# A change to a kernel

A Trainium2 kernel in raw Bass. Each change is traced through the code before it is run; then its result is given, and at the end why.

## The inputs

From the reference program:

~~~python
kernel_name = 'mk_gnn_resnorm_d4_gnn_r16_a76f2f'
~~~

The reference program's inputs, by name, type and shape:

~~~text
x: float32 [6250, 256]
src: int32 [100000]
dst: int32 [100000]
edge_attr_128: float32 [100000, 128]
edge_weight: float32 [100000]
L0_gnn_W: float32 [256, 256]
L0_gnn_b: float32 [256]
L1_gnn_W1: float32 [256, 256]
L1_gnn_b1: float32 [256]
L1_gnn_W2: float32 [256, 256]
L1_gnn_b2: float32 [256]
L1_gnn_eps: float32 []
L1_gnn_gamma: float32 [256]
L1_gnn_beta: float32 [256]
L2_gnn_eps: float32 [1]
L2_gnn_W1: float32 [256, 256]
L2_gnn_b1: float32 [256]
L2_gnn_g1: float32 [256]
L2_gnn_be1: float32 [256]
L2_gnn_W2: float32 [256, 256]
L2_gnn_b2: float32 [256]
L2_gnn_g2: float32 [256]
L2_gnn_be2: float32 [256]
L3_gnn_w_W: float32 [256, 256]
L3_gnn_w_b: float32 [256]
L3_gnn_ew_W: float32 [128, 256]
L3_gnn_ew_b: float32 [256]
L3_gnn_a_W: float32 [768, 1]
L3_gnn_a_b: float32 [1]
~~~

## The kernel

This version passes the check below. Parts that the changes do not touch are left out, as marked.

~~~python
from contextlib import ExitStack
import concourse.bass as bass
from concourse import mybir
P = 128
ALU = mybir.AluOpType
ACT = mybir.ActivationFunctionType
F32 = mybir.dt.float32
I32 = mybir.dt.int32
BF16 = mybir.dt.bfloat16
U8 = mybir.dt.uint8
AX_X = mybir.AxisListType.X
N_NODES = 6250
N_EDGES = 100000
D = 256
D_EDGE = 128
KC = D // P
# ... lines 17 to 53 left out
EC = 4
ES = SC * SG // EC
AR = 4
# ... lines 57 to 75 left out
def wait(eng, sem, n):
    if not isinstance(n, int) or n > 0:
        eng.wait_ge(sem, n)
# ... lines 79 to 122 left out
    for i in range(RG3):
        body(i, 0, i)
    with eng.Fori(1, ITERS // RG3) as b:
        for u in range(RG3):
            body(b * RG3 + u, b, u)
    body(ITERS - 1, ITERS // RG3, 0)
def ring_group_3(b, u, k):
    return b, u * RG + k
def edge_piece(eng, n, edge_round):
    first, end = PIECES[n]
    edge_round(first)
    with eng.Fori(first + 1, end - 1) as i:
        edge_round(i)
    edge_round(end - 1, last=True)
def each_batch(body, first=0, end=NB):
    for b in range(first, end):
        body(b, b % 2, min(SB, T - b * SB))
def gnn_program(nc, a, out):
    with ExitStack() as ctx:
        def sb(name, shape, dt=F32):
            return ctx.enter_context(nc.sbuf_tensor(name, shape, dt))
        table = [nc.dram_tensor(f"table{i}", [NPAD, HW if i == 3 else D], F32).ap() for i in range(4)]
        rec_src = nc.dram_tensor("rec_src", [LIST + SPARE, 4], F32).ap()
        rec_dst = nc.dram_tensor("rec_dst", [LIST + SPARE, 2], F32).ap()
        X = sb("X", [P, T, D])
        ACC = sb("ACC", [P, T * D])
        ZT = sb("ZT", [P, T * HW])
        meta_src = sb("meta_src", [P, SLOTS, 4])
        meta_dst = sb("meta_dst", [P, SLOTS3, 2])
        tile_src = sb("tile_src", [P, SUMS + 1], I32)
        tile_dst = sb("tile_dst", [P, SUMS + 1], I32)
        reset = sb("reset", [P, SLOTS3])
        cslot = sb("cslot", [P, SLOTS3])
        sel_x = sb("sel_x", [P, P])
        unit_at = sb("unit_at", [P, 2 * (UC + 1) + UC], I32)
        unit_tile = sb("unit_tile", [P, UC])
        donor = sb("donor", [P, 2, 52], U8)
        W = sb("W", [P, 2 * KC, D])
        bc = sb("bc", [P, 3, D])
        ewW = sb("ewW", [P, D])
        xT = sb("xT", [P, 2, KC, SB * P])
        z1 = sb("z1", [P, SB * D])
        ident = sb("ident", [P, P])
        iota = sb("iota", [P, P])
        ones = sb("ones", [P, P])
        before = sb("before", [P, P])
        bias16 = sb("bias16", [P, 2, D], BF16)
        ones16 = sb("ones16", [P, P], BF16)
        col = sb("col", [P, 24])
        ends = sb("ends", [P, 3, 3, T])
        small = sb("small", [P, 6, T])
# ... lines 174 to 180 stand in the diff
        unordered = sb("unordered", [P, 2])
        seen = sb("seen", [P, 1], I32)
        token = sb("token", [P, 1])
        lane_no = sb("lane_no", [P, 1])
        att = sb("att", [P, 5, G])
        runmax = sb("runmax", [P, 2, 1 + G])
        corr = sb("corr", [P, 2, G])
        rsum = sb("rsum", [P, 2, G])
        ev = sb("ev", [P, G])
        bias = sb("bias", [P, 2, G])
        mv = sb("mv", [P, KC, 8])
        acc3 = ACC[:, :].rearrange("p (t w) -> p t w", w=D)
        accd = acc3[:, :, 0:D]
        ztf = ZT[:, 0:KC * NPAD].rearrange("p (k n) -> p k n", k=KC)
        ht = ZT[:, :].rearrange("p (t w) -> p t w", w=HW)
        o = T * HW - R * HW
        ring = ZT[:, o:].rearrange("p (s w) -> p s w", w=HW)
        o = T * HW - R3 * HW
        ring_3 = ZT[:, o:].rearrange("p (s w) -> p s w", w=HW)
        o = 0
        logit = ZT[:, o:o + G * P].rearrange("p (s e) -> p s e", e=P)
        o += G * P
        probT = ZT[:, o:o + G * P].rearrange("p (s e) -> p s e", e=P)
        assert o + G * P <= T * HW - R3 * HW
        sel = xT[:, :, :, :].rearrange("p q k n -> p q (k n)")[:, :, 0:G * P].rearrange("p b (s e) -> p b s e", e=P)
        other_out = z1[:, :].rearrange("p (q j d) -> p q j d", q=1, j=SB)
        other = z1[:, 0:G * P].rearrange("p (s e) -> p s e", e=P)
        rows_ = ZT[:, 0:15 * COLS].rearrange("p (r c) -> p r c", c=COLS)
        key = [rows_[:, 0].bitcast(I32), rows_[:, 1].bitcast(I32)]
        bucket, pos = rows_[:, 2], rows_[:, 3]
        run = [rows_[:, 4], rows_[:, 5]]
        ibuf = rows_[:, 6].bitcast(I32)
        rec_of = [rows_[:, 7].bitcast(I32), rows_[:, 8].bitcast(I32)]
        pay_src = ZT[:, 9 * COLS:13 * COLS].rearrange("p (c f) -> p c f", f=4)
        pay_dst = ZT[:, 13 * COLS:15 * COLS].rearrange("p (c f) -> p c f", f=2)
        pay = [pay_src, pay_dst]
        mask = ACC[:, 0:T * COLS // 4].bitcast(U8).rearrange("p (b c) -> p b c", b=T)
        o = T * COLS // 4
        attr = ACC[:, o:o + AR * EC * D_EDGE].rearrange("p (b c d) -> p b c d", b=AR, d=D_EDGE)
        assert o + AR * EC * D_EDGE <= T * D
        sidx = z1[:, 0:SG * SC].bitcast(I32).rearrange("p (k c) -> p k c", k=SG)
        spay = z1[:, SG * SC:3 * SG * SC].rearrange("p (k c f) -> p k c f", k=SG, f=2)
        slot_no = reset
        later, giving, of_bin, of_place = [cslot[0:T, i * 64:i * 64 + T] for i in range(4)]
        row_key, row_units = ends[:, 0, 0, :], ends[:, 0, 1, :]
        row_starts, row_whole, row_flag = [ends[:, 1, j, :] for j in range(3)]
        row_filled, row_need, row_line = [ends[:, 2, j, :] for j in range(3)]
        row_from = small[:, 3, :]
        one_hot = cslot[0:T, 0:SLOTS]
        one_hot_3 = cslot[0:T, :]
        cols = att[:, :, :].rearrange("p i g -> p (i g)")
        bins = corr[:, :, :].rearrange("p i g -> p (i g)")
        end_at = ends[:, 0, 2, :].bitcast(I32)
        Xf = X[:, :, :].rearrange("p t d -> p (t d)")
        job_xT = [None, z1[:, 0:2 * D], bc[:, 0:2, :].rearrange("p v d -> p (v d)")]
        job_z = z1[:, 2 * D:4 * D]
        stats = [cslot[:, 0:KC * n * 6].rearrange("p (k b s) -> p k b s", k=KC, b=n) for n in (NJ, NB)]
        b2_left, b2_term = ZT[:, 0:D], ZT[:, D:D + P].bitcast(BF16)
        unit_rows = [ZT[:, 0:(UC + 1) * P * f].rearrange("p (c e f) -> p c e f", e=P, f=f) for f in (4, 2)]
        assert (UC + 1) * P * 4 <= T * HW - R * HW
        flat_src = meta_src[:, :, :].rearrange("p s f -> p (s f)")
        wsum = flat_src[:, 0:SLOTS3 + 1]
        past_3 = flat_src[0:T, 1024:1024 + SLOTS3]
# ... lines 244 to 254 stand in the diff
        meta = [meta_src, meta_dst, meta_src, meta_dst]
        value_3 = tile_dst[:, 0:SLOTS3].bitcast(F32)
        bin_tile = [tile[:, 0:SUMS].rearrange("p (b i) -> p b i", i=BIN + 1) for tile in (tile_src, tile_dst)]
        table_at = [flat_dst[:, 400:400 + SUMS], z1[:, 128:128 + SUMS]]
        def job_norms(n):
            o = 24 if n == 2 else 0
            return ends[:, 1, :, :].rearrange("p i t -> p (i t)")[:, o:o + 24].rearrange("p (j s) -> p j s", j=2)
        def norms(n):
            o = 160 + (2 * SB * 12 if n == 2 else 0)
            return cslot[:, o:o + 2 * SB * 12].rearrange("p (q j s) -> p q j s", q=2, j=SB)
        EWB, A3, B1, L2B1, G1, BE1, L2B2, G2, BE2 = range(0, 18, 2)
        EPS1, EPS2, AB = 18, 19, 20
        ps = ctx.enter_context(nc.psum_tensor("ps", [P, 8, 512], F32))
        psf = ps[:, :, :].rearrange("p b c -> p (b c)")
        lane_x = [ends[:, 0, n, :] for n in range(2)]
        node_no = ps[:, 7, 0:P]
        cross_sum = ps[:, 6, 0:D]
# ... lines 272 to 277 stand in the diff
            return (7 if c == UC else c), 0
        def list_3(c, i):
            n = min(P, SLOTS3 - c * P)
            return ps[:, (0, 1, 2, 3, 6, 7, 0)[c], i * P:i * P + n]
        def slot_done(n, j):
            return n + (2 if j % 2 == 0 and j + 1 < G else 1)
        def att_bank(q):
            return psf[:, (4 + 2 * q) * 512:(4 + 2 * q) * 512 + G * P]
        names = """units_known pads_set list_ready list_in list_psum listed cross_ready lanes_ready chain_psum
          bin_psum bins_ready offset_psum order_known branch_chain past_psum x_head split_chain scat2_ready token2 edge_part split_ready w_ready weighed one_ready
          keys_compared start_psum placed place_psum place_known offsets_3 tables_ready bias_split job_in job_w job_step0 job_step3 acc_zeroed
          scaled mask_part run_done prefix_out ew_psum lin_ready consts
          ident_ready zeroed keys_in x_in fill_in table_in stored weights_in
          cols_in dve_chain counted prefix scanned ranked carried record_ready ends_ready
          endT_psum past_ready tile_ready wT_psum wT_ready xT_psum
          xT_sbuf z_psum z_sbuf y_psum y_used attrT_psum attrT_sbuf ez_psum pay_ready
          idx_token sel_ready summed added eps_ready
          ln_step2 ln_step3 job_step1a job_step1b job_step1c job_step0b job_step3b stats_may act_may rows_done scale_ready acc_scaled bn_in
          bn_var bn_sqrt bn_scale bn_applied back_psum back_used s1_ready h_step h_relu c_psum
          c_ready ht_ready ev_ready ne_ready mask_logit t_psum max_ready bias_ready
          corr_ready probT_ready p_psum"""
        sem = {n: ctx.enter_context(nc.semaphore(n)) for n in names.split()}
        gathered = [ctx.enter_context(nc.semaphore(f"gathered{i}")) for i in range(RG3)]
        scattered = [ctx.enter_context(nc.semaphore(f"scattered{i}")) for i in range(SG)]
        ln_var = [ctx.enter_context(nc.semaphore(f"ln_var{i}")) for i in range(5)]
        ln_ready = [ctx.enter_context(nc.semaphore(f"ln_ready{i}")) for i in range(5)]
        ln_sqrt = [ctx.enter_context(nc.semaphore(f"ln_sqrt{i}")) for i in range(5)]
        fetched = [ctx.enter_context(nc.semaphore(f"fetched{i}")) for i in range(UC + 1)]
        scattered2 = [ctx.enter_context(nc.semaphore(f"scattered2_{i}")) for i in range(SG)]
        attr_in = [ctx.enter_context(nc.semaphore(f"attr_in{i}")) for i in range(AR)]
        TABLE_IN = [16 * (NB + T * i) for i in range(4)]
        ROWS = [0, NJ, 2 * NJ, 2 * NJ + NB]
        WEIGHTS = [80, 160, 192, 256]
        XB = {0: 0, 1: NB, 2: NB + NJ, 3: NB + 2 * NJ}
        XS = {0: 0, 1: 2 * NB, 2: 2 * NB + NJ, 3: 2 * NB + 2 * NJ}
        ZB = {1: 0, 2: NJ, "2b": 2 * NJ}
        YB = {0: 0, 1: NB, 3: NB + NJ}
        JB = {1: 0, 2: NJ}
        ESTEPS = COLS // EC
        KEYS_IN = 7 * 16
        FILL_IN = 4 * 16
        def ring_filled(layer, r, k):
            n = (2 + k) % RG
            return gathered[n], r * (16 * G) + 16 * G * (layer * RING_USES[n] + 1 + (2 + k) // RG)
        def ring_slots_3(e):
            return slice(e % RG3 * G, (e % RG3 + 1) * G)
        def ring_filled_3(b, e):
            n = e % RG3
            return gathered[n], b * (RG * 16 * G) + 16 * G * (3 * RING_USES[n] + e // RG3 + 1)
        def tiles(view, b, nt):
            return view[:, b * SB:b * SB + nt] if isinstance(b, int) else view[:, bass.ds(b * SB, nt)]
        def nodes(b, n):
# ... lines 330 to 355 left out
        def _(sp):
# ... lines 357 to 364 left out
            sp.dma_start(bc[:, 0, :], a["L0_gnn_b"].rearrange("(a d) -> a d", a=1).to_broadcast([P, D])).then_inc(sem["weights_in"], 16)
            sp.dma_start(ewW[:, :], a["L3_gnn_ew_W"]).then_inc(sem["weights_in"], 16)
            aw = a["L3_gnn_a_W"].rearrange("n o -> (n o)")
            sp.dma_start(bc[:, 1, :], aw[2 * D:3 * D].rearrange("(a d) -> a d", a=1).to_broadcast([P, D])).then_inc(sem["weights_in"], 16)
            sp.dma_start(bc[:, 2, :], a["L3_gnn_ew_b"].rearrange("(a d) -> a d", a=1).to_broadcast([P, D])).then_inc(sem["weights_in"], 16)
# ... lines 370 to 373 left out
            with nc.allow_non_contiguous_dma(reason="a few hundred words, once"):
# ... lines 375 to 378 left out
                for c, v in ((EPS1, a["L1_gnn_eps"]), (EPS2, a["L2_gnn_eps"]), (AB, a["L3_gnn_a_b"])):
                    sp.dma_start(col[:, c:c + 1], v.rearrange("(a d) -> a d", a=1).to_broadcast([P, 1])).then_inc(sem["cols_in"], 16)
# ... lines 381 to 391 left out
            def load_attr(i, u0=0, u1=ES):
                for u in range(u0, u1):
                    n = i * ES + u
                    wait(sp, sem["pay_ready"], n - (AR - 1))
                    c = bass.ds(n * EC, EC)
                    sp.dma_start(attr[0:120, u % AR, :, :], rows[0:120, c, :]).then_inc(attr_in[u % AR], 16)
                    sp.dma_start(attr[120:EP, u % AR, :, :], rows[120:EP, c, :]).then_inc(attr_in[u % AR], 16)
            for n, (first, past) in enumerate(PIECES):
                load_attr(first, 0, AR)
                if n > 0:
                    each_batch(store0, ROWS_AT[n - 1], ROWS_AT[n])
                load_attr(first, AR, ES)
# ... lines 404 to 407 left out
            def load_weights(w1, w2, vectors):
# ... lines 409 to 411 left out
                for j, v in enumerate(vectors):
                    sp.dma_start(bc[:, j, :], v.rearrange("(a d) -> a d", a=1).to_broadcast([P, D])).then_inc(sem["weights_in"], 16)
# ... lines 414 to 420 left out
            sp.wait_ge(sem["pay_ready"], ESTEPS)
# ... lines 422 to 448 left out
        def _(pool):
# ... lines 450 to 490 left out
            def scatter_src(c0, c1):
                for c in range(c0, c1):
                    if c % (SC * SG) == 0 and c // (SC * SG) in BLOCKS:
                        pool.wait_ge(sem["record_ready"], BLOCKS.index(c // (SC * SG)) + 1)
                    if c % EC == 0:
                        pool.wait_ge(sem["pay_ready"], c // EC + 1)
# ... lines 497 to 507 left out
            def fetch_list_3():
# ... lines 509 to 513 left out
                for c in range(UC):
# ... lines 515 to 517 left out
                    pool.tensor_tensor(keys, keys, unit_tile[0:n, c:c + 1].to_broadcast([n, P]), ALU.subtract).then_inc(sem["lanes_ready"], 1)
# ... lines 519 to 537 left out
                for s in range(SLOTS3 if layer == 3 else SLOTS):
                    if layer < 2 and s % CH == 0:
                        pool.wait_ge(sem["listed"], layer * UC + s // CH + 1)
                    if layer == 3 and s == 0:
                        pool.wait_ge(sem["listed"], 3 * UC)
                    if s >= depth:
                        used = s - depth
                        pool.wait_ge(sem["summed"], layer * SUMS + (used + 1 if layer == 3 else used + used // BIN + 2))
                    pool.indirect_dma_start(
                        rows[:, s % depth, 0:width], None, table[layer],
                        bass.IndirectOffsetOnAxis(ap=ids[:, s, 0:1].bitcast(I32), axis=0)).then_inc(gathered[s // G % groups], 16)
            pool.wait_ge(sem["fill_in"], FILL_IN)
            scatter_src(0, COLS)
            pool.wait_ge(sem["list_in"], 16)
            with pool.If(read_order(pool) > 0):
                pool.wait_ge(sem["idx_token"], 1)
                pool.tensor_tensor(token[0:1, :], token[0:1, :], token[0:1, :], ALU.add).then_inc(sem["token2"], 1)
                scatter_dst()
                pool.wait_ge(sem["token2"], SITERS * SG + 1)
                for k in range(SG):
                    pool.wait_ge(scattered2[k], 16 * SC * SITERS)
            for k in range(SG):
                pool.wait_ge(scattered[k], 16 * COLS // SG)
            fetch_list(0, rec_src)
            gather(0)
            fetch_list(1, rec_dst)
            gather(1)
            gather(2)
            fetch_list_3()
            split_last_bias()
            gather(3)
        @block.scalar
        def _(act):
            def copy_xT(phase, used, used0):
                def body(b, q, nt):
                    wait(act, sem["xT_psum"], b + (XB[phase] + 1))
                    wait(act, sem[used], b + (used0 - 1))
                    for k in range(KC):
                        nc.scalar.copy(xT[:, q, k, 0:nt * P], ps[:, 2 * q + k, 0:nt * P]).then_inc(sem["xT_sbuf"], 1)
                return body
            act.wait_ge(sem["wT_psum"], 1)
            act.wait_ge(sem["weights_in"], WEIGHTS[0])
            nc.scalar.copy(W[:, KC:2 * KC, :], ps[:, 6, :].rearrange("p (k d) -> p k d", k=KC)).then_inc(sem["wT_ready"], 1)
            def rows0(b, q, nt):
                copy_xT(0, "y_psum", YB[0])(b, q, nt)
                wait(act, sem["y_psum"], b + 1)
                wait(act, sem["table_in"], b * 16)
                nc.scalar.copy(z1[:, 0:nt * D], psf[:, 512 * 4:512 * 4 + nt * D]).then_inc(sem["y_used"], 1)
            act.wait_ge(sem["cols_in"], 16 * 12)
            act.wait_ge(sem["fill_in"], FILL_IN)
            act.wait_ge(sem["ew_psum"], 1)
            nc.scalar.copy(ewT, ps[:, 6, 0:D]).then_inc(sem["lin_ready"], 1)
# ... lines 590 to 596 stand in the diff
                wait(act, sem["ez_psum"], n - 3)
                nc.scalar.copy(attrT[:, u % 4, :], ps[:, u % 2, :]).then_inc(sem["attrT_sbuf"], 1)
            def hand_scatter(i):
                for k in range(SG):
                    wait(act, scattered2[k], i * (16 * SC))
                    c = bass.ds(i * (SG * SC) + k * SC, SC)
                    nc.scalar.copy(sidx[:, k, :], rec_of[1][:, c]).then_inc(sem["scat2_ready"], 1)
                    nc.scalar.copy(spay[:, k, :, 0:2], pay[1][:, c, :]).then_inc(sem["scat2_ready"], 1)
            def edge_round(i, last=False):
                for u in range(ES):
                    if not (last and u == ES - 1):
                        copy_attrT(i * ES + u + 1, u + 1)
            for n, (first, end) in enumerate(PIECES):
                if n > 0:
                    each_batch(rows0, ROWS_AT[n - 1], ROWS_AT[n])
                copy_attrT(first * ES, 0)
                edge_piece(act, n, edge_round)
            with act.If(read_order(act) > 0):
                act.wait_ge(sem["record_ready"], len(BLOCKS))
                act.wait_ge(sem["table_in"], TABLE_IN[0])
                rounds(act, SITERS, hand_scatter)
            def root_job(n):
                def body(j):
                    act.wait_ge(ln_var[n], j + 1)
                    s = job_norms(n)[:, 0:in_job(j), :]
                    nc.scalar.activation(s[:, :, 9], s[:, :, 8], ACT.Sqrt).then_inc(ln_sqrt[n], 1)
                return body
            def normalize_job(n, layer, which):
                def body(j):
                    rows = x_rows(own_tiles(mybir.EngineType.Activation, which, places(j)))
                    act.wait_ge(ln_ready[n], j + 1)
                    act.sem_inc(sem["act_may"], 1)
                    for i, row in enumerate(rows):
                        ins = nc.scalar.activation(row, place(acc3, j, i), ACT.Identity, scale=job_norms(n)[:, i, 10:11],
                                                   bias=job_norms(n)[:, i, 11:12])
                    ins.then_inc(sem["rows_done"], 1)
                    act.wait_ge(sem["rows_done"], j + (ROWS[layer] + 1))
                    act.sem_inc(sem["act_may"], 1)
                    nc.scalar.activation(pair(ACC, j), ones[:, 0:1].to_broadcast([P, in_job(j) * D]), ACT.Copy,
                                         scale=0.0).then_inc(sem["acc_zeroed"], 1)
                return body
            def copy_pair(layer, j):
                n = in_job(j) * P
                act.wait_ge(sem["xT_psum"], j + (XB[layer] + 1))
                wait(act, sem["z_psum"], j + ZB[layer])
                into = job_xT[layer].rearrange("p (k n) -> p k n", k=KC)[:, :, 0:n]
                nc.scalar.copy(into, ps[:, 4, :].rearrange("p (k n) -> p k n", k=KC)[:, :, 0:n]).then_inc(sem["xT_sbuf"], 1)
            def hidden_pair(j):
                n = in_job(j) * P
                act.wait_ge(sem["z_psum"], j + (ZB[1] + 1))
                act.wait_ge(sem["y_psum"], j + YB[1])
                for m in range(KC):
# ... lines 649 to 771 left out
            def exponentials(g, q):
# ... lines 773 to 777 left out
                for j in range(G):
                    nc.scalar.activation(probT[:, j, :], att_bank(q)[:, j * P:(j + 1) * P], ACT.Exp,
                                         bias=bias[:, q, j:j + 1], accum_out=rsum[:, q, j:j + 1]).then_inc(sem["probT_ready"], 1)
            def copy_probs(g, q):
                wait(act, sem["p_psum"], g + 1)
                wait(act, sem["summed"], g * G + (3 * SUMS - G))
                nc.scalar.copy(sel[:, q, :, :].rearrange("p s e -> p (s e)"), att_bank(q)).then_inc(sem["sel_ready"], 1)
# ... lines 785 to 831 left out
        def _(pe):
# ... lines 833 to 839 left out
            def order_tiles(n):
# ... lines 841 to 853 left out
                nc.tensor.matmul(ps[:, 7, 400:400 + T], cols[0:T, 31:32].to_broadcast([T, P]), of_place, start=True, stop=True)
                nc.tensor.matmul(ps[:, 7, 340:340 + T], cols[0:T, 3:4].to_broadcast([T, P]), of_place, start=True,
# ... lines 856 to 864 left out
                for bank, at, val in ((6, 400, bins[0:T, 1:2]), (6, 450, cols[0:T, 17:18]), (7, 400, bins[0:T, 7:8])):
                    nc.tensor.matmul(ps[:, bank, at:at + T], val.to_broadcast([T, P]), ident[0:T, 0:T], start=True, stop=True)
# ... lines 867 to 869 left out
            def order_slots_3():
                pe.wait_ge(sem["offsets_3"], 1)
                for c in range(UC):
                    n = min(P, SLOTS3 - c * P)
                    mm = nc.tensor.matmul(ps[0:n, 7, 480 + 2 * c:482 + 2 * c], one_hot_3[:, c * P:c * P + n], endT[0:T, 0, 2:4],
                                          start=True, stop=True)
                mm.then_inc(sem["offset_psum"], 1)
            def turn_list(n):
                for c in (UC, *range(UC)):
                    pe.wait_ge(fetched[c], 16 * (n + 1))
                    m = T if c == UC else CH
                    bank, at = list_home(n, c)
                    for f in range((4, 2)[n]):
                        mm = nc.tensor.transpose(ps[:, bank, at + f * m:at + (f + 1) * m], unit_rows[n][0:m, c, :, f], ident[0:m, 0:m])
                    mm.then_inc(sem["list_psum"], 1)
            def turn(phase, view):
                def body(b, q, nt):
                    wait(pe, sem["xT_sbuf"], b * 2 + (XS[phase] - 2))
                    src = tiles(view, b, nt)
                    for k in range(KC):
                        for j in range(nt):
                            mm = nc.tensor.transpose(ps[:, 2 * q + k, j * P:(j + 1) * P],
                                                     src[:, j, k * P:(k + 1) * P], ident[:, :])
                    mm.then_inc(sem["xT_psum"], 1)
                return body
            def rows_out(b, nt, lhs, w0, b0, used0, bias_row=None):
                wait(pe, sem["y_used"], b + used0)
                for j in range(nt):
                    o = ps[:, b0 + j // 2, (j % 2) * D:(j % 2 + 1) * D]
                    if bias_row is not None:
                        nc.tensor.matmul(o, ones16[:, :], bias_row, start=True, stop=False)
                    for k in range(KC):
                        mm = nc.tensor.matmul(o, lhs(k, j), W[:, w0 + k, :], start=(k == 0 and bias_row is None),
                                              stop=(k == KC - 1))
                mm.then_inc(sem["y_psum"], 1)
            def columns_out(b, q, nt, rhs, w0, batch0):
                wait(pe, sem["z_sbuf"], 2 * batch0 + max(b - 1, 0) * 2)
                for m in range(KC):
                    for k in range(KC):
                        mm = nc.tensor.matmul(ps[:, 4 + 2 * q + m, 0:nt * P], W[:, w0 + k, m * P:(m + 1) * P], rhs(k),
                                              start=(k == 0), stop=(k == KC - 1))
                mm.then_inc(sem["z_psum"], 1)
            pe.wait_ge(sem["weights_in"], WEIGHTS[0])
            pe.wait_ge(sem["ident_ready"], 2)
            for k in range(KC):
                for m in range(KC):
                    mm = nc.tensor.transpose(ps[:, 6, k * D + m * P:k * D + (m + 1) * P],
                                             W[:, m, k * P:(k + 1) * P], ident[:, :])
            mm.then_inc(sem["wT_psum"], 1)
            pe.wait_ge(sem["wT_ready"], 1)
            pe.wait_ge(sem["zeroed"], 5)
            pe.wait_ge(sem["split_ready"], 2)
            def first_rows(b, q, nt):
                if b * SB == HEAD_TILES:
                    pe.wait_ge(sem["x_in"], 32)
                turn(0, X)(b, q, nt)
                wait(pe, sem["xT_sbuf"], b * 2 + 2)
                rows_out(b, nt, lambda k, j: xT[:, q, k, j * P:(j + 1) * P], KC, 4, YB[0], bias16[:, 0, :])
            pe.wait_ge(sem["cols_in"], 16 * 12)
            for m in range(KC):
                mm = nc.tensor.transpose(ps[:, 6, m * P:(m + 1) * P], ewW[:, m * P:(m + 1) * P], ident[:, :])
# ... lines 931 to 943 stand in the diff
                wait(pe, sem["attrT_sbuf"], n - 1)
                for j in range(EC):
                    mm = nc.tensor.transpose(ps[:, q, j * P:(j + 1) * P], attr[:, u % AR, j, :], ident[:, :])
                mm.then_inc(sem["attrT_psum"], 1)
            def edge_z(i, u):
                q, n = u % 2, i * ES + u
                wait(pe, sem["attrT_sbuf"], n + 1)
                wait(pe, sem["pay_ready"], n - 1)
# ... lines 952 to 958 stand in the diff
                    if not (last and u == ES - 1):
                        turn_attr(i, u + 1)
                    edge_z(i, u)
            for n, (first, end) in enumerate(PIECES):
                if n > 0:
                    pe.wait_ge(sem["pay_ready"], first * ES)
                    pe.wait_ge(sem["x_head"], 16)
                    each_batch(first_rows, ROWS_AT[n - 1], ROWS_AT[n])
                    pe.wait_ge(sem["y_used"], ROWS_AT[n])
                turn_attr(first, 0)
                edge_piece(pe, n, edge_round)
            order_tiles(0)
            order_slots_3()
            counts(1)
            order_tiles(1)
            pe.wait_ge(sem["tables_ready"], 2)
            pe.wait_ge(sem["pay_ready"], ESTEPS)
            pe.wait_ge(sem["attrT_sbuf"], ESTEPS)
            turn_list(0)
            def slot_sums(layer, r, k):
                g, n = group_of(r, k), sums_until(layer, r, k)
                first = 1 if k % 2 == 0 else 0
                wait(pe, *ring_filled(layer, r, k))
                wait(pe, sem["sel_ready"], g + (layer * GROUPS + 1))
                if first:
                    wait(pe, sem["cross_ready"], bin_of(r, k) + (layer * T + 1))
                    wait(pe, sem["added"], n - BIN)
                    nc.tensor.matmul(cross_sum, sel_x[:, :], ring[:, (2 + k) % RG * G, 0:D], start=True,
                                     stop=True).then_inc(sem["summed"], 1)
                for j in range(G):
                    if j % 2 == 0:
                        wait(pe, sem["added"], n + j - (G - 2))
                    nc.tensor.matmul(slot_sum(j), sel[:, k % 2, j, :], ring[:, (2 + k) % RG * G + j, 0:D],
                                     start=True, stop=True).then_inc(sem["summed"], 1)
            def slot_sums_3(g, q, b, e):
                wait(pe, *ring_filled_3(b, e))
                wait(pe, sem["sel_ready"], g + (3 * GROUPS + 1))
                for j in range(G):
                    n = g * G + (3 * SUMS + j)
                    if j % 2 == 0:
                        wait(pe, sem["added"], n - G + min(2, G - j))
                    nc.tensor.matmul(slot_sum(j), sel[:, q, j, :], ring_3[:, ring_slots_3(e), 0:D][:, j, :],
                                     start=True, stop=True).then_inc(sem["summed"], 1)
            def keep_warm(bank):
                nc.tensor.matmul(ps[:, bank, :].rearrange("p (j e) -> p j e", e=P), ident[:, :],
                                 ident[:, :].rearrange("p (o e) -> p o e", o=1).to_broadcast([P, 4, P]), start=True, stop=True)
            def sums_round(r):
                for k in quarters(r):
                    slot_sums(0, r, k)
            for r in range(-1, 1):
                sums_round(r)
# ... lines 1010 to 1013 left out
            def turn_pair(layer, j):
                wait(pe, sem["job_in"], JB[layer] + j + 1)
                pe.wait_ge(sem["xT_sbuf"], XS[layer] + j)
                for k in range(KC):
                    for i in range(in_job(j)):
                        mm = nc.tensor.transpose(ps[:, 4, k * D + i * P:k * D + (i + 1) * P],
                                                 acc3[:, 2 * j + i, k * P:(k + 1) * P], ident[:, :])
                mm.then_inc(sem["xT_psum"], 1)
            def columns_pair(layer, j):
# ... lines 1023 to 1027 left out
                for m in range(KC):
                    for k in range(KC):
                        mm = nc.tensor.matmul(ps[:, 5, m * D:m * D + n], W[:, k, m * P:(m + 1) * P],
                                              job_xT[layer][:, k * D:k * D + n], start=(k == 0), stop=(k == KC - 1))
                mm.then_inc(sem["z_psum"], 1)
            def rows_pair(j):
# ... lines 1034 to 1036 left out
                for i in range(in_job(j)):
                    o = y_pair(j, i)
                    nc.tensor.matmul(o, ones16[:, :], bias16[:, 0, :], start=True, stop=False)
                    for k in range(KC):
                        mm = nc.tensor.matmul(o, job_z[:, k * D + i * P:k * D + (i + 1) * P], W[:, KC + k, :], start=False,
                                              stop=(k == KC - 1))
                mm.then_inc(sem["y_psum"], 1)
# ... lines 1044 to 1075 left out
            def turn_list_3(c):
                n = min(P, SLOTS3 - c * P)
                pe.wait_ge(sem["lanes_ready"], c + 1)
                for i, f in enumerate((0, 1, 3)):
                    mm = nc.tensor.transpose(list_3(c, i), rows_3[c][0:n, :, f], ident[0:n, 0:n])
                mm.then_inc(sem["list_psum"], 1)
# ... lines 1082 to 1100 left out
            def turn_back(b, q, nt):
                pe.wait_ge(sem["bn_applied"], (NB + b + 1) * KC)
                wait(pe, sem["back_used"], b - 1)
                for j in range(nt):
                    for k in range(KC):
                        c = (j % 2) * D + k * P
                        src = ztf[:, k, nodes(b, nt * P)][:, j * P:(j + 1) * P]
                        mm = nc.tensor.transpose(ps[:, 2 * q + j // 2, c:c + P], src, ident[:, :])
                mm.then_inc(sem["back_psum"], 1)
# ... lines 1110 to 1127 left out
            def turn_logits(g, q):
                wait(pe, sem["mask_logit"], g + 1)
                wait(pe, sem["sel_ready"], g + (3 * GROUPS - 1))
                for j in range(G):
                    mm = nc.tensor.transpose(att_bank(q)[:, j * P:(j + 1) * P], logit[:, j, :], ident[:, :])
                mm.then_inc(sem["t_psum"], 1)
            def turn_probs(g, q):
                wait(pe, sem["probT_ready"], (g + 1) * G)
                for j in range(G):
                    mm = nc.tensor.transpose(att_bank(q)[:, j * P:(j + 1) * P], probT[:, j, :], ident[:, :])
                mm.then_inc(sem["p_psum"], 1)
# ... lines 1139 to 1160 left out
        def _(dve):
# ... lines 1162 to 1173 left out
            v.memset(attr[96:P, :, :, :], 0.0).then_inc(sem["zeroed"], 1)
# ... lines 1175 to 1183 left out
            def tile_counts(n, which):
# ... lines 1185 to 1192 left out
                with dve.Fori(0, T) as b:
                    v.tensor_scalar(mask[:, bass.ds(b, 1), :].rearrange("p o c -> p (o c)"), bucket,
                                    iota[:, bass.ds(b, 1)], None, ALU.is_equal, ALU.add,
                                    accum_out=small[:, which, bass.ds(b, 1)]).then_inc(sem["counted"], 1)
# ... lines 1197 to 1201 left out
                v.tensor_copy(small[:, 2, :], ps[:, 7, 64:64 + T]).then_inc(sem["prefix_out"], 1)
                dve.wait_ge(sem["prefix_out"], n + 1)
# ... lines 1204 to 1381 left out
                    v.tensor_scalar(into[:, slots, 0].bitcast(I32), found[:, 0, :], float(N_NODES - 1), None, ALU.min)
                    if n == 0:
                        v.tensor_copy(into[:, slots, 2], found[:, 2, :])
                        v.tensor_copy(into[:, slots, 3], found[:, 3, :])
                    v.tensor_tensor(into[:, slots, 1], found[:, 1, :], table_at[n][:, slots], ALU.subtract).then_inc(sem["listed"], 1)
                dve.wait_ge(sem["listed"], (n + 1) * UC)
                link(v.tensor_scalar(lane_x[n], into[:, 0:SLOTS:BIN, 1], -float(P), None, ALU.add))
            def take_list_3():
                for c in range(UC):
                    n = min(P, SLOTS3 - c * P)
                    slots = slice(c * P, c * P + n)
                    dve.wait_ge(sem["list_psum"], 2 * (UC + 1) + c + 1)
                    v.tensor_scalar(meta_dst[:, slots, 0].bitcast(I32), list_3(c, 0), float(N_NODES - 1), None, ALU.min)
                    v.tensor_copy(meta_dst[:, slots, 1], list_3(c, 1))
                    v.tensor_copy(value_3[:, slots], list_3(c, 2)).then_inc(sem["listed"], 1)
                dve.wait_ge(sem["listed"], 3 * UC)
                v.tensor_scalar(past_3, slot_no[0:T, :], endT[0:T, 0, 1:2], None, ALU.is_ge).then_inc(sem["past_ready"], 1)
            def slot_tiles_3():
                dve.wait_ge(sem["past_psum"], 1)
                h = SLOTS3 // 2
                for j in range(2):
                    ins = v.tensor_scalar(tile_src[:, j * h:(j + 1) * h], ps[:, 2 + j, 0:h], float(T - 1), float(D), ALU.min, ALU.mult)
                ins.then_inc(sem["tile_ready"], 1)
            def rank_block(which, block, c0, c1):
                base = (which * (len(BLOCKS) - 1) + block) * T
                for b in range(T):
                    wait(dve, sem["ranked"], base + b - 1)
                    if c0 > 0:
                        wait(dve, sem["carried"], (block - 1) * T + b + 1)
                    v.tensor_tensor_scan(run[b % 2][:, c0:c1], ones[:, 0:1].to_broadcast([P, c1 - c0]), mask[:, b, c0:c1],
                                         small[:, 5, b:b + 1], ALU.mult, ALU.add).then_inc(sem["scanned"], 1)
                    dve.wait_ge(sem["scanned"], base + b + 1)
                    if c1 < COLS:
                        v.tensor_copy(small[:, 5, b:b + 1], run[b % 2][:, c1 - 1:c1]).then_inc(sem["carried"], 1)
                    wait(dve, sem["ranked"], base + b)
                    v.copy_predicated(pos[:, c0:c1], mask[:, b, c0:c1], run[b % 2][:, c0:c1]).then_inc(sem["ranked"], 1)
                dve.wait_ge(sem["ranked"], base + T)
                v.tensor_copy(rec_of[which][:, c0:c1], pos[:, c0:c1]).then_inc(sem["record_ready"], 1)
                dve.wait_ge(sem["record_ready"], which * (len(BLOCKS) - 1) + block + 1)
            def rank_src(block):
                rank_block(0, block, BLOCKS[block] * SC * SG, BLOCKS[block + 1] * SC * SG)
            tile_counts(0, 0)
            bases()
            spare_rows()
            rank_src(0)
            link(v.tensor_copy(pay_dst[:, :, 0], key[0]))
            v.tensor_copy(pay_dst[:, :, 1], key[1]).then_inc(sem["list_ready"], 1)
            dve.wait_ge(sem["cols_in"], 16 * 12)
            v.tensor_scalar(col[:, EPS1:EPS2 + 1], col[:, EPS1:EPS2 + 1], 1.0, None, ALU.add).then_inc(sem["eps_ready"], 1)
            dve.wait_ge(sem["weights_in"], WEIGHTS[0])
            dve.wait_ge(sem["fill_in"], FILL_IN)
            link(v.memset(zsum[:, :, :, :], 0.0))
# ... lines 1434 to 1451 stand in the diff
            edge_round(0)
            for block in range(1, len(RANK_AT)):
                with dve.Fori(max(RANK_AT[block - 1], 1), RANK_AT[block]) as i:
                    edge_round(i)
                rank_src(block)
            with dve.Fori(RANK_AT[-1], SITERS) as i:
                edge_round(i)
            dve.wait_ge(sem["pay_ready"], ESTEPS)
            bin_lanes()
            order_tiles(0)
            order_slots_3()
            tile_counts(1, 1)
            bases()
            with dve.If(read_order(dve) > 0):
                linked[0] = "branch_chain"
                spare_rows()
                rank_block(1, 0, 0, COLS)
                linked[0] = "dve_chain"
            dve.wait_ge(sem["table_in"], TABLE_IN[0])
            order_tiles(1)
            dve.wait_ge(sem["x_in"], 32)
            link(v.memset(ACC[:, :], 0.0))
            take_list(0)
            def select(layer, r, k):
                g, m = group_of(r, k), meta[layer]
                if layer == 2:
                    wait(dve, sem["scaled"], g)
                else:
                    wait(dve, sem["summed"], sums_until(layer, r, k - 1))
                into, done = (other, "one_ready") if layer == 2 else (sel[:, k % 2, :, :], "sel_ready")
                v.tensor_tensor(into, node_no.rearrange("p (o e) -> p o e", o=1).to_broadcast([P, G, P]),
                                m[:, bass.ds(g * G, G), 1:2].to_broadcast([P, G, P]), ALU.is_equal).then_inc(sem[done], 1)
                if k % 2 == 0:
                    b = bin_of(r, k)
                    lane = lane_x[layer % 2][:, bass.ds(b, 1)]
                    if layer == 2:
                        weight = m[:, bass.ds(g * G, 1), 2:3].rearrange("p o f -> p (o f)")
                        wait(dve, sem["summed"], sums_until(2, r, k - 1))
                        v.tensor_scalar(sel_x[:, :], iota[:, :], lane, weight, ALU.is_equal, ALU.mult).then_inc(sem["cross_ready"], 1)
                    else:
                        v.tensor_scalar(sel_x[:, :], iota[:, :], lane, None, ALU.is_equal).then_inc(sem["cross_ready"], 1)
            def registers(tiles, at, n):
                _, found = nc.values_load_multi_w_load_instructions(
                    tiles[0:1, bass.ds(at, n)], engines=(mybir.EngineType.DVE,), min_val=0,
                    max_val=(T - 1) * D, skip_runtime_bounds_check_because="a slot's tile is one of T")
                return found
            def tile_sums(tiles, i, k):
                return registers(tiles, i * R + k * G, G)
            def accumulate(layer, r, k):
                first = 1 if k % 2 == 0 else 0
                into = registers((tile_src, tile_dst, tile_src)[layer], sums_until(0, r, k), G + first)
# ... lines 1503 to 1691 left out
            def node_rows(b, q, nt):
# ... lines 1693 to 1698 left out
                for j in range(nt):
# ... lines 1700 to 1702 left out
                    v.scalar_tensor_tensor(tile_of(X, b, j), row, 1.0, bc[:, 1, :], ALU.mult, ALU.mult,
                                           accum_out=s1[:, one])
                    ins = v.scalar_tensor_tensor(other_out[:, 0, j, :], row, 1.0, bc[:, 2, :], ALU.mult, ALU.mult,
                                                 accum_out=s2[:, one])
# ... lines 1707 to 1855 left out
~~~

## The check

Each version is built for the chip and then run in the instruction-level simulator with its race detector on. The run must end, and the outputs must be finite and agree with the reference within bounds. A version can fail by a data race, a semaphore race, a deadlock, NaN or inf, wrong values, a read of memory that it has not written, or a refusal by the build. The simulator fills memory that was never written with NaN and refuses most reads of bytes that still belong to an earlier tile.

## Change 1, to the kernel above

~~~diff
--- before.py
+++ after.py
@@ -174,7 +174,7 @@
         s1 = sb("s1", [P, T])
         s2 = sb("s2", [P, T])
         lin = sb("lin", [P, KC + 1])
-        zsum = sb("zsum", [P, 2, 2, EC])
+        zsum = sb("zsum", [P, 2, 1, EC])
         endT = sb("endT", [P, 3, 4])
         tile_at = sb("tile_at", [P, 2, T], I32)
         next_key = sb("next_key", [P, 1], I32)
@@ -244,11 +244,10 @@
         rows_3 = [flat_src[:, c * 4 * P:(c + 1) * 4 * P].rearrange("p (e f) -> p e f", f=4) for c in range(UC - 1)]
         rows_3.append(z1[:, 0:4 * P].rearrange("p (e f) -> p e f", f=4))
         relu_out = flat_src[:, 0:2 * EC * D].rearrange("p (q j d) -> p q j d", q=2, j=EC)
-        line_out = flat_src[:, 2 * EC * D:2 * EC * (D + P)].rearrange("p (q j d) -> p q j d", q=2, j=EC)
         a_relu = bc[:, 1, :]
         flat_dst = meta_dst[:, :, :].rearrange("p s f -> p (s f)")
         ewT = flat_dst[:, 0:D]
-        w_line = flat_dst[:, D:D + P]
+        w_line = flat_dst[:, D:D + 1]
         term = z1[:, 0:D].bitcast(BF16).rearrange("p (i d) -> p i d", i=2)
         left = z1[:, D:3 * D].rearrange("p (i d) -> p i d", i=2)
         attrT = xT[:, :, :, :].rearrange("p q k n -> p (q k) n")
@@ -272,6 +271,8 @@
         def y_pair(j, i):
             bank = 6 if isinstance(j, int) and j >= NJ - 2 else 5
             return ps[:, bank, i * D:(i + 1) * D]
+        def line_sum(q):
+            return ps[:, 6 + q, 400:400 + EC]
         def slot_sum(j):
             return ps[:, j // 2, (j % 2) * D:(j % 2 + 1) * D]
         def list_home(n, c):
@@ -590,7 +591,7 @@
             nc.scalar.activation(lin[:, 0:KC], col[:, A3:A3 + KC], ACT.Copy, scale=SLOPE).then_inc(sem["lin_ready"], 1)
             nc.scalar.activation(a_relu, a_relu, ACT.Copy, scale=1.0 - SLOPE).then_inc(sem["w_ready"], 1)
             act.wait_ge(sem["ew_psum"], 2)
-            nc.scalar.copy(w_line, ps[:, 6, D:D + P]).then_inc(sem["w_ready"], 1)
+            nc.scalar.copy(w_line, ps[:, 6, D:D + 1]).then_inc(sem["w_ready"], 1)
             nc.scalar.copy(lin[:, KC:KC + 1], ps[:, 6, D + P:D + P + 1]).then_inc(sem["w_ready"], 1)
             def copy_attrT(n, u):
                 wait(act, sem["attrT_psum"], n + 1)
@@ -931,13 +932,14 @@
             mm.then_inc(sem["ew_psum"], 1)
             pe.wait_ge(sem["lin_ready"], 2)
             for m in range(KC):
-                nc.tensor.matmul(ps[:, 6, D:D + P], lin[:, m:m + 1].to_broadcast([P, P]), ewT[:, m * P:(m + 1) * P],
+                nc.tensor.matmul(ps[:, 6, D:D + 1], ewT[:, m * P:(m + 1) * P], lin[:, m:m + 1],
                                  start=(m == 0), stop=(m == KC - 1))
             for m in range(KC):
                 mm = nc.tensor.matmul(ps[:, 6, D + P:D + P + 1], col[:, EWB + m:EWB + m + 1].to_broadcast([P, P]),
                                       lin[:, m:m + 1], start=(m == 0), stop=(m == KC - 1))
             mm.then_inc(sem["ew_psum"], 1)
             counts(0)
+            pe.wait_ge(sem["prefix_out"], 1)
             def turn_attr(i, u):
                 q, n = u % 2, i * ES + u
                 wait(pe, attr_in[u % AR], i * (32 * ES // AR) + 32 * (u // AR + 1))
@@ -952,7 +954,8 @@
                 for j in range(EC):
                     o = ps[:, 2 + 2 * q + j // 2, (j % 2) * D:(j % 2 + 1) * D]
                     nc.tensor.matmul(o, ones16[:, :], bias16[:, 1, :], start=True, stop=False)
-                    mm = nc.tensor.matmul(o, attrT[:, u % 4, j * P:(j + 1) * P], ewW[:, :], start=False, stop=True)
+                    nc.tensor.matmul(o, attrT[:, u % 4, j * P:(j + 1) * P], ewW[:, :], start=False, stop=True)
+                    mm = nc.tensor.matmul(line_sum(q)[:, j:j + 1], attrT[:, u % 4, j * P:(j + 1) * P], w_line, start=True, stop=True)
                 mm.then_inc(sem["ez_psum"], 1)
             def edge_round(i, last=False):
                 for u in range(ES):
@@ -1434,18 +1437,15 @@
             dve.wait_ge(sem["w_ready"], 3)
             def edge_sums(i, u):
                 q, n = u % 2, i * ES + u
-                wait(dve, sem["edge_part"], n * 8)
+                wait(dve, sem["edge_part"], n * EC)
                 wait(dve, sem["ez_psum"], n + 1)
                 for j in range(EC):
                     z = ps[:, 2 + 2 * q + j // 2, (j % 2) * D:(j % 2 + 1) * D]
                     v.scalar_tensor_tensor(relu_out[:, q, j, :], z, 0.0, a_relu, ALU.max, ALU.mult,
                                            accum_out=zsum[:, q, 0, j:j + 1]).then_inc(sem["edge_part"], 1)
-                for j in range(EC):
-                    v.scalar_tensor_tensor(line_out[:, q, j, :], attr[:, u % AR, j, :], 1.0, w_line, ALU.mult, ALU.mult,
-                                           accum_out=zsum[:, q, 1, j:j + 1]).then_inc(sem["edge_part"], 1)
-                wait(dve, sem["edge_part"], n * 8 + 8)
+                wait(dve, sem["edge_part"], n * EC + EC)
                 v.scalar_tensor_tensor(pay_src[:, bass.ds(n * EC, EC), 3], zsum[:, q, 0, :], lin[:, KC:KC + 1],
-                                       zsum[:, q, 1, :], ALU.add, ALU.add).then_inc(sem["pay_ready"], 1)
+                                       line_sum(q), ALU.add, ALU.add).then_inc(sem["pay_ready"], 1)
             def edge_round(i):
                 for u in range(ES):
                     edge_sums(i, u)
~~~

### Trace

1. The hunks, in order.
- `zsum` shrinks to `[P, 2, 1, EC]`.
- `line_out` is removed; `w_line` becomes one column, `flat_dst[:, D:D + 1]`.
- New `line_sum(q)` is `ps[:, 6 + q, 400:400 + EC]`: banks 6 and 7, columns 400 to 403.
- ScalarE copies one column of bank 6 into `w_line`.
- The `w_line` matmul swaps operands and writes `ps[:, 6, D:D + 1]`.
- PE gains `pe.wait_ge(sem["prefix_out"], 1)` after `counts(0)`.
- `edge_z` gains one matmul per j into `line_sum(q)`, which now carries `ez_psum`.
- `edge_sums` loses the `line_out` loop, counts `edge_part` in EC, and reads `line_sum(q)`.

2. The value of `w_line`. `ewT` block m is the transpose of `ewW[:, m*P:(m+1)*P]`: partition d holds `ewW[e, m*P+d]` at column e. The old matmul gave `out[p, e] = sum_d lin[d, m] * ewT[d, m*P+e]`, one row on all partitions. The new one has stationary `ewT` block [128, 128] and moving `lin[:, m:m + 1]` [128, 1], so `out[e, 0]` is the same sum with e on the partition. Is the accumulation sound? `start=(m == 0)` opens the group at column 256 and m = 1 closes it. The next group, at column 384, starts afterwards. The Trainium skill, PSUM — Partial Sum Buffer, says a first matmul clears the written-bits of the bank and not the data, so column 256 stays readable. The copy waits on `ew_psum` 2. Value and layout are right.

3. The new matmul in `edge_z`. `attrT` block j has the feature on the partition and the edge on the column. With moving `w_line` [128, 1], `out[edge, 0] = sum_e attr[edge, j, e] * w[e]`, which the old `accum_out` formed. Operands are fp32 in SBUF, the output fp32 in PSUM, `start=True, stop=True`. Each j overwrites its own column 400 + j and leaves the others' data. The `z` groups sit in banks 2 to 5, so their bits are untouched.

4. The final DVE instruction. Inputs are `zsum[:, q, 0, :]` in SBUF, the scalar `lin[:, KC:KC + 1]` in SBUF and `line_sum(q)` in PSUM, shape [128, 4]. One PSUM tensor input is within the limit. `zsum` index 1 on the third axis is no longer named in the printed lines, and the memset uses full slices.

5. `edge_part`. There are 4 increments per step now. At n = 0 the first wait is skipped and the second asks 4. At n = 1 the waits are 4 and 8. At the last step n = ESTEPS - 1 they are 4n and 4·ESTEPS. These agree with `n * EC` and `n * EC + EC`.

6. Reuse of `line_sum(q)` over steps. PE writes it in step n after `wait(pe, sem["pay_ready"], n - 1)`. The DVE reader of step n - 2 brings `pay_ready` to n - 1. For n = 2, q = 0, bank 6: the wait asks 1, given by step 0's final instruction. For n = 3, bank 7: the wait asks 2, given by step 1. DVE reads after `ez_psum` n + 1, now on the last `line_sum` matmul; the Trainium skill, TensorE: Matmul & The Clock Gate, says matmuls finish in program order. While DVE reads bank 6 + q for step n, PE writes the other bank for n + 1. The steady state holds, last step included.

7. The removed loop. It read `attr[:, u % AR]` on DVE and had no waits of its own. `load_attr` still waits on `pay_ready` n - 3, which follows `ez_psum`, `attrT_sbuf` and `attrT_psum` of step n - 4, hence the transposes that read that slot. `copy_attrT` waits on `ez_psum` n - 3, which now covers the new read of `attrT` as well. Nothing is lost.

8. Bank 7 at the start. DVE reads `ps[:, 7, 64:64 + T]` and increments `prefix_out`. The new PE wait puts step 1's write to bank 7 after that read, and it cannot deadlock: the copy depends on `counts(0)`, issued earlier. The body of `counts` is left out.

9. The first read of `w_line` by PE. The writer is `nc.scalar.copy(w_line, ps[:, 6, D:D + 1]).then_inc(sem["w_ready"], 1)`. Before the change only DVE read it, behind `dve.wait_ge(sem["w_ready"], 3)`. PE now reads it at n = 0 and has no printed wait on `w_ready`. Its waits are `prefix_out` 1, `attr_in`, `attrT_sbuf` n + 1 = 1, and `pay_ready` -1, skipped. Does one of them follow the copy?
- `prefix_out` 1 comes from `tile_counts(0, 0)`, which DVE runs before its wait on `w_ready`. It carries no order.
- `attrT_sbuf` 1 comes from `copy_attrT(first * ES, 0)`. On ScalarE the sequence is the `w_line` copy, the `lin` copy, a wait on `attrT_psum` 1, a skipped wait on `ez_psum` -3, and the `attrT` copy with its increment.
ScalarE never waits on `w_ready` itself. So the only link is that a later ScalarE instruction has completed. The Trainium skill, PSUM — Partial Sum Buffer, calls the ScalarE queue strict FIFO and says an increment attached to an engine instruction fires at that instruction's completion. It states completion in program order for matmuls; for an earlier ScalarE write the Trainium skill does not say it in those words.

10. The same link for bank 6. ScalarE reads columns 256 and 384 of bank 6, and PE writes column 400 of bank 6 at n = 0. Disjoint columns of one bank still collide if they overlap in time. The link is again `attrT_sbuf` 1. Here the two reads come from an in-order engine, two instructions and one instruction ahead of a copy of [128, 512] that itself starts only after `attrT_psum`. An in-order pipeline that has finished the third instruction has passed the first two through it, so the write of `w_line` and both reads precede the increment. This reading rests on the FIFO property; no explicit wait confirms it. From n = 2 on, `pay_ready` gives a chain through DVE's `w_ready` 3.

11. Piece boundaries. `first_rows` calls `rows_out` with `b0` = 4, banks `4 + j // 2`, and `turn` uses banks `2 * q + k`, 0 to 3. PE waits on `pay_ready` `first * ES` before and on `y_used` `ROWS_AT[n]` after. Even if nt reaches banks 6 and 7, both sides are fenced, and `line_sum` is rewritten with `start=True`.

12. After the loop. `order_tiles(0)` writes `ps[:, 7, 400:400 + T]` and `ps[:, 6, 400:...]`, over the columns of `line_sum`. Can it overtake DVE's last reads? The matmuls read `cols`, `of_place` and `bins`, and DVE runs `dve.wait_ge(sem["pay_ready"], ESTEPS)` before `bin_lanes()` and its own `order_tiles(0)`. The waits at the head of PE's `order_tiles` are left out. `order_slots_3` waits on `offsets_3` first. During the loop DVE's `rank_src` blocks touch SBUF only.

13. Weighing. Values, operands, counts and the steady-state fences close on printed lines, and no fault is certain. Two possible data races remain. The riskier is PE's read of `w_line` and write of bank 6 at n = 0, ordered only by `wait(pe, sem["attrT_sbuf"], n + 1)` on a later instruction of the same FIFO queue. The other is the overwrite of columns 400 onward in `order_tiles(0)`, whose waits are not printed. The forecast is a pass, with a data race as the failure if the link of step 10 is not counted as an order.

Verdict before the run: it passes the check (chance of passing: 62 in 100).

### Result

The version passed the check. It also gave the right result on a Trainium2 chip.

## Why change 1 passed

A near version failed with a data race:

~~~text
PsumBankConflict: PSUM bank conflict (core 0): DVE READ(ps) and the earlier PE WRITE(ps) both use PSUM bank 6, partitions 0-31, and nothing orders them: the earlier instruction is PE instruction #48 and engine DVE is only synchronized with PE instructions through #32.
Prior Instruction I-20166 :  PE Matmult out=[dt.float32@ps_set+3479:[[4096, 128], [1, 1]]] in=[dt.float32@meta_dst_set+256:[[1664, 128], [1, 1]], dt.float32@xT_set+896:[[2048, 128], [1, 128]]] start_tensor_calc=True stop_tensor_calc=True tile_size=(128, 128) tile_position=(0, 0)  update:S[ez_psum]++1
[cut]
~~~

From that version to this one:

~~~diff
--- before.py
+++ after.py
@@ -273,5 +273,5 @@
             return ps[:, bank, i * D:(i + 1) * D]
         def line_sum(q):
-            return ps[:, 6, 400 + q * EC:400 + (q + 1) * EC]
+            return ps[:, 6 + q, 400:400 + EC]
         def slot_sum(j):
             return ps[:, j // 2, (j % 2) * D:(j % 2 + 1) * D]
@@ -940,4 +940,5 @@
             mm.then_inc(sem["ew_psum"], 1)
             counts(0)
+            pe.wait_ge(sem["prefix_out"], 1)
             def turn_attr(i, u):
                 q, n = u % 2, i * ES + u
~~~

The weakest place is `line_sum(q)`, which PE writes while DVE still works one step behind. Of DVE's work, `edge_z` at step n waits only on `pay_ready` `n - 1`, which DVE gives on finishing step n - 2. PE's step n can therefore overlap DVE's read for step n - 1. The line `ps[:, 6 + q, 400:400 + EC]` puts those two steps in different banks, and the wait fences the reuse of a bank two steps later.

The near version kept both parities in bank 6, with the same matmul and the same read. The write in its message is `ps_set+3479`, and 3479 = 6·512 + 407: q = 1, j = 3, the matmul that carries `ez_psum`. Its inputs agree: `meta_dst_set+256` is `w_line`, and `xT_set+896` = 512 + 3·128 is `attrT` slot 1, j = 3. The DVE instruction is cut from the message. The only printed DVE read of bank 6 in the edge loop is the final instruction of `edge_sums`, here that of the step before, on columns 400 to 403. The gap from #32 to #48 is 16, one step of 4 transposes and 12 matmuls.

The rule is the one step 10 uses: two engines on one bank and quadrant collide even at disjoint columns. The message agrees with it. The near version on a chip: not run.

The trace in hindsight. Step 6 decided it: "PE writes the other bank for n + 1" names the separation that the near version lacked. Step 13 ranked the first read of `w_line` as the riskiest access, while the near version broke at the steady-state overlap in bank 6. Step 10 rested on a guess, that `attrT_sbuf` 1 implies completion of the two earlier ScalarE copies. The detector reported no race there, and the chip run gave right values. Neither shows whether that link or a wait in left-out lines, such as the body of `counts`, gave the order. Steps 8 and 12 rested on left-out lines, the body of `counts` and the waits of `order_tiles`; the run reported no race at either place.

To carry over. When a double-buffered PSUM result is written by PE and read by DVE one step behind, and nothing orders that write and that read, check that the two parities lie in different banks or different quadrants and not merely in different columns of one bank and quadrant. Then check that the wait before each write covers the reader of two steps earlier.
